# A change to a kernel

A Trainium2 kernel in raw Bass. Each change is traced through the code before it is run; then its result is given, and at the end why.

## The inputs

From the reference program:

~~~python
kernel_name = 'mk_flamingo_gated_d4_seqx_r4_c07a69'
~~~

The reference program's inputs, by name, type and shape:

~~~text
x: float32 [32, 112, 256]
ctx_1024: float32 [32, 375, 256]
mask_BxS2_bk0: bool [32, 375]
mask_BxSxS2_fk0: float32 [32, 112, 375]
mask_BxS2_bf1: bool [32, 375]
mask_BxSxS2_ik1: int32 [32, 112, 375]
g_xattn: float32 [4]
g_ffn: float32 [4]
L0_xattn_Wq: float32 [256, 256]
L0_xattn_bq: float32 [256]
L0_xattn_Wk: float32 [256, 256]
L0_xattn_bk: float32 [256]
L0_xattn_Wo: float32 [256, 256]
L0_xattn_bo: float32 [256]
L0_ffn_Wr: float32 [256, 8]
L0_ffn_norm_w: float32 [8, 256]
L0_ffn_Wg: float32 [8, 256, 512]
L0_ffn_Wu: float32 [8, 256, 512]
L0_ffn_Wd: float32 [8, 512, 256]
L0_ffn_f_norm: float32 [256]
L0_ffn_fWg: float32 [256, 128]
L0_ffn_fWu: float32 [256, 128]
L0_ffn_fWd: float32 [128, 256]
L1_ffn_ew: float32 [6, 3]
L1_ffn_act_w: float32 [6]
L1_ffn_We: float32 [20, 256, 256]
L1_ffn_be: float32 [20, 256]
L1_ffn_Wq: float32 [6, 256, 256]
L1_ffn_Wk: float32 [6, 256, 256]
L1_ffn_Wv: float32 [6, 256, 256]
L1_ffn_Wo: float32 [6, 256, 256]
L1_ffn_ln_g: float32 [256]
L1_ffn_ln_b: float32 [256]
L2_xattn_Wq: float32 [256, 256]
L2_xattn_bq: float32 [256]
L2_xattn_Wk: float32 [256, 256]
L2_xattn_bk: float32 [256]
L2_xattn_Wv: float32 [256, 256]
L2_xattn_bv: float32 [256]
L2_xattn_Wo: float32 [256, 256]
L2_xattn_bo: float32 [256]
L2_ffn_ternary_weight: int32 [256, 256]
L2_ffn_bias: float32 [256]
L2_ffn_act_scale: float32 []
L3_xattn_gamma: float32 [256]
L3_xattn_beta: float32 [256]
L3_ffn_router_w: float32 [8, 256]
L3_ffn_router_b: float32 [8]
L3_ffn_expert_weights: float32 [8, 256, 256]
~~~

## The kernel

This version passes the check below. Parts that the changes do not touch are left out, as marked.

~~~python
import concourse.bass as bass
from concourse import mybir
from itertools import count as counter
F32 = mybir.dt.float32
U32 = mybir.dt.uint32
I32 = mybir.dt.int32
U8 = mybir.dt.uint8
ALU = mybir.AluOpType
ACT = mybir.ActivationFunctionType
AX = mybir.AxisListType
B, S, D, L = 32, 112, 256, 375
P = 128
# ... lines 13 to 25 left out
def sb(nc, name, shape, dtype):
    return nc.alloc_sbuf_tensor(f"{name}_{next(SERIAL)}", shape, dtype)
# ... lines 28 to 128 left out
def first_attention(k, m):
    nc = k.nc
    CT, XR, AHEAD, LAG = 4, 4, 10, 3
    with nc.cleanup_on_exit():
# ... lines 133 to 152 left out
        add = sb(nc, "add", [S, 2, L], F32)
# ... lines 154 to 163 left out
        names = ("stats_done mean_done eps_added rstd_done normed bias_added xn_transposed xn_t_copied q_done q_copied qbk_copied mask_copied masks_done "
                 "scores_done logits_done probs_done probs_transposed probs_t_copied att_done att_copied out_done inv_done gain_done residual_done")
        s = {n: sem(nc, n) for n in names.split()}
        ctx_loaded = [sem(nc, f"ctx{j}_loaded") for j in range(NB)]
        with nc.Block() as block:
            @block.sync
            def _(sp):
# ... lines 171 to 175 left out
                for j in range(CT, B):
                    sp.wait_ge(s["scores_done"], j - CT + 1)
# ... lines 178 to 194 left out
            def _(pool):
                def norm_scale(g):
                    cut = slice(g * GROUP, (g + 1) * GROUP)
                    pool.wait_ge(s["mean_done"], (g + 1) * GROUP)
                    pool.tensor_scalar(var_eps[:, cut], mean_var[:, cut, 1], LN_EPS, None, ALU.add).then_inc(s["eps_added"], 1)
                    pool.wait_ge(s["eps_added"], g + 1)
                    pool.tensor_tensor(rstd[:, cut], var_eps[:, cut], k.neg_half[0:S, 0:GROUP], ALU.pow).then_inc(s["rstd_done"], 1)
# ... lines 202 to 212 left out
                def add_bias(j):
                    x = batch(k.x_sb, j)
                    pool.wait_ge(s["normed"], j + 1)
# ... lines 216 to 236 left out
            def _(dve):
                def statistics(j):
# ... lines 239 to 242 left out
                    dve.bn_stats(stats[:, j, :], batch(k.x_sb, j)).then_inc(s["stats_done"], 1)
                    dve.wait_ge(s["stats_done"], j + 1)
                    dve.bn_aggr(mean_var[:, j, :], stats[:, j, :]).then_inc(s["mean_done"], 1)
                def norm(j):
                    dve.wait_ge(s["rstd_done"], j // GROUP + 1)
                    dve.wait_ge(s["mean_done"], j + 1)
                    if j >= XR:
                        dve.wait_ge(s["xn_transposed"], j - XR + 1)
                    dve.tensor_scalar(xn[:, j % XR, :], batch(k.x_sb, j), mean_var[:, j, 0:1], rstd[:, j:j + 1], ALU.subtract, ALU.mult).then_inc(s["normed"], 1)
# ... lines 252 to 254 left out
                def mask_scores(j):
                    u, v = j % 2, j % LAG
                    dve.wait_ge(s["scores_done"], j + 1)
# ... lines 258 to 260 left out
                    dve.tensor_tensor_reduce(out=probs[:, v, :], in0=k.ps[0:S, SCORE + u, 0:L], in1=add[:, u, :], scale=1.0, scalar=BIG,
# ... lines 262 to 274 left out
                def out_statistics(j):
                    dve.wait_ge(s["residual_done"], j + 1)
                    dve.bn_stats(m.stats[:, j, :], batch(k.x_sb, j)).then_inc(m.s["stats_done"], 1)
                def out_mean(j):
                    dve.wait_ge(m.s["stats_done"], j + 1)
                    dve.bn_aggr(m.mean_var[:, j, :], m.stats[:, j, :]).then_inc(m.s["mean_done"], 1)
# ... lines 281 to 319 left out
            def _(act):
                def copy_xn(j):
                    u = j % 2
                    act.wait_ge(s["xn_transposed"], j + 1)
                    if j >= 2:
                        act.wait_ge(s["q_done"], j - 1)
                    act.activation(xn_t[:, u, :, :], k.ps[:, XNT, 0:DC * S].rearrange("p (c q) -> p c q", c=DC), ACT.Copy).then_inc(s["xn_t_copied"], 1)
                def copy_q(j):
                    u = j % 2
                    act.wait_ge(s["q_done"], j + 1)
                    if j >= 2:
                        act.wait_ge(s["scores_done"], j - 1)
                    for a in range(DC):
                        ins = act.activation(q_t[:, u, a, :], k.ps[:, Q, a * S:(a + 1) * S], ACT.Identity, bias=w.c0[:, a:a + 1])
                    ins.then_inc(s["q_copied"], 1)
                def exp(j):
                    v = j % LAG
                    act.wait_ge(s["logits_done"], j + 1)
                    act.activation(probs[:, v, :], probs[:, v, :], ACT.Exp, bias=neg_top[:, v:v + 1], scale=-1.0,
# ... lines 339 to 359 left out
                for j in range(B + LAG):
# ... lines 361 to 372 left out
                    if j == 20:
                        act.wait_ge(m.s["shared_loaded"], 80)
                        for c in range(DC):
                            act.activation(m.fwu[:, c, :], m.fwu[:, c, :], ACT.Copy, scale=m.f_norm[:, c:c + 1])
            @block.tensor
            def _(pe):
                def transpose_xn(j):
                    pe.wait_ge(s["normed"], j + 1)
                    if j:
                        pe.wait_ge(s["xn_t_copied"], j)
                    for c in range(DC):
                        mm = pe.transpose(k.ps[:, XNT, c * S:(c + 1) * S], xn[:, j % XR, c * P:(c + 1) * P], k.ident[0:S, 0:S])
                    mm.then_inc(s["xn_transposed"], 1)
                def project_q(j):
                    u = j % 2
                    pe.wait_ge(s["xn_t_copied"], j + 1)
# ... lines 389 to 397 left out
                def scores(j):
# ... lines 399 to 405 left out
                    mm.then_inc(s["scores_done"], 1)
# ... lines 407 to 452 left out
def masked_attention(k):
    nc = k.nc
    layer = 3
    SCALE = D ** -0.5
    MASKED = 9e15
    CT, MR, LAG, XR, AHEAD = 4, 3, 3, 4, 10
    mask_dram = k.inputs["mask_BxSxS2_ik1"]
    with nc.cleanup_on_exit():
        mask_in = sb(nc, "mask_in", [S, MR, 2, L], I32)
# ... lines 462 to 470 left out
        add = sb(nc, "add", [S, 2, L], F32)
# ... lines 472 to 485 left out
        names = ("rows_loaded rows_scaled stats_done mean_done eps_added rstd_done normed xn_transposed xn_t_copied scores_done masked_ready sized add_done "
                 "kept_done logits_done probs_done probs_transposed probs_t_copied att_done gain_done residual_done "
# ... lines 488 to 491 left out
        mask_loaded = [sem(nc, f"mask{j}_loaded") for j in range(MR)]
        with nc.Block() as block:
            @block.sync
            def _(sp):
                def load_masks(q):
                    if q >= MR:
                        sp.wait_ge(s["sized"], 2 * (q - MR + 1))
                    sp.dma_start(mask_in[:, q % MR, :, :], mask_dram[q, :, 0:2 * L].rearrange("s (u l) -> s u l", u=2)).then_inc(mask_loaded[q % MR], 16)
                def load_ctx_t(j):
                    if j >= CT:
                        sp.wait_ge(s["scores_done"], j - CT + 1)
# ... lines 503 to 510 left out
            def _(pool):
                def norm_scale(g):
                    cut = slice(g * GROUP, (g + 1) * GROUP)
                    pool.wait_ge(s["mean_done"], (g + 1) * GROUP)
                    pool.tensor_scalar(var_eps[:, cut], mean_var[:, cut, 1], LN_EPS, None, ALU.add).then_inc(s["eps_added"], 1)
                    pool.wait_ge(s["eps_added"], g + 1)
                    pool.tensor_tensor(rstd[:, cut], var_eps[:, cut], k.neg_half[0:S, 0:GROUP], ALU.pow).then_inc(s["rstd_done"], 1)
                def add_beta(j):
# ... lines 519 to 521 left out
                    pool.wait_ge(s["normed"], j + 1)
# ... lines 523 to 543 left out
            def _(dve):
                def statistics(j):
                    dve.bn_stats(stats[:, j, :], batch(k.x_sb, j)).then_inc(s["stats_done"], 1)
                    dve.wait_ge(s["stats_done"], j + 1)
                    dve.bn_aggr(mean_var[:, j, :], stats[:, j, :]).then_inc(s["mean_done"], 1)
                def norm(j):
                    dve.wait_ge(s["rstd_done"], j // GROUP + 1)
                    dve.wait_ge(s["mean_done"], j + 1)
                    if j >= XR:
                        dve.wait_ge(s["xn_transposed"], j - XR + 1)
                    dve.tensor_scalar(xn[:, j % XR, :], batch(k.x_sb, j), mean_var[:, j, 0:1], rstd[:, j:j + 1], ALU.subtract, ALU.mult).then_inc(s["normed"], 1)
                def mask_scores(j):
                    u, v = j % 2, j % LAG
                    dve.wait_ge(s["scores_done"], j + 1)
                    dve.wait_ge(s["add_done"], j + 1)
                    if j >= 2:
                        dve.wait_ge(s["logits_done"], j - 1)
                    dve.scalar_tensor_tensor(kept[:, u, :], add[:, u, :], 0.0, k.ps[0:S, SCORE + u, 0:L], ALU.is_equal, ALU.mult).then_inc(s["kept_done"], 1)
                    dve.wait_ge(s["kept_done"], j + 1)
                    if j >= LAG:
                        dve.wait_ge(s["probs_transposed"], j - LAG + 1)
                    dve.tensor_tensor_reduce(out=probs[:, v, :], in0=kept[:, u, :], in1=add[:, u, :], scale=1.0, scalar=BIG,
# ... lines 566 to 607 left out
            def _(act):
                def add_mask(j):
                    u = j % 2
                    act.wait_ge(mask_loaded[j // 2 % MR], 16 * (j // 2 // MR + 1))
                    act.activation(size[:, u, :], mask_in[:, j // 2 % MR, u, :], ACT.Abs).then_inc(s["sized"], 1)
# ... lines 613 to 615 left out
                    act.activation(add[:, u, :], size[:, u, :], ACT.Relu, bias=masked[:, :], scale=-MASKED).then_inc(s["add_done"], 1)
                def copy_xn(j):
                    u = j % 2
                    act.wait_ge(s["xn_transposed"], j + 1)
                    if j >= 2:
                        act.wait_ge(s["scores_done"], j - 1)
                    act.activation(xn_t[:, u, :, :], k.ps[:, XNT + u, 0:DC * S].rearrange("p (c q) -> p c q", c=DC), ACT.Copy,
                                   scale=-SCALE).then_inc(s["xn_t_copied"], 1)
                def exp(j):
                    v = j % LAG
                    act.wait_ge(s["logits_done"], j + 1)
                    act.activation(probs[:, v, :], probs[:, v, :], ACT.Exp, bias=neg_top[:, v:v + 1], scale=-1.0,
# ... lines 628 to 654 left out
            def _(pe):
                def transpose_xn(j):
                    u = j % 2
                    pe.wait_ge(s["normed"], j + 1)
                    if j >= 2:
                        pe.wait_ge(s["xn_t_copied"], j - 1)
                    for c in range(DC):
                        mm = pe.transpose(k.ps[:, XNT + u, c * S:(c + 1) * S], xn[:, j % XR, c * P:(c + 1) * P], k.ident[0:S, 0:S])
                    mm.then_inc(s["xn_transposed"], 1)
                def scores(j):
                    u = j % 2
                    pe.wait_ge(s["xn_t_copied"], j + 1)
                    pe.wait_ge(ctx_t_loaded[j % CT], 16 * (j // CT + 1))
                    if j >= 2:
                        pe.wait_ge(s["kept_done"], j - 1)
                    for c in range(DC):
                        mm = pe.matmul(k.ps[0:S, SCORE + u, 0:L], xn_t[:, u, c, :], ctx_t[:, j % CT, c, :], start=c == 0, stop=c == DC - 1)
                    mm.then_inc(s["scores_done"], 1)
# ... lines 673 to 710 left out
def mixture_weights(k, w):
# ... lines 712 to 733 left out
    names = "shared_loaded norms_loaded iota_ready tables_done gate_scaled up_scaled stats_done mean_done scale_step xr_scales_done r_invs_done"
    w.s = {n: sem(nc, n) for n in names.split()}
def token_scales(k, w, pool, g, part):
# ... lines 737 to 739 left out
    if part == 0:
        pool.wait_ge(s["mean_done"], (g + 1) * G)
# ... lines 742 to 752 left out
def route_tokens(k, w):
# ... lines 754 to 756 left out
    with nc.cleanup_on_exit():
# ... lines 758 to 784 left out
        names = ("normed transposed xt_copied logits_done logits_read exps_done best_found routes_done places_done places_read dve_step put_ready "
                 "gate_done gated_done up_done hidden_done down_done self_added added")
        s = {n: sem(nc, n) for n in names.split()}
        scattered = [sem(nc, f"scattered{g}") for g in range(GROUPS)]
        with nc.Block() as block:
# ... lines 790 to 809 left out
            def _(dve):
# ... lines 811 to 817 left out
                def normalise(g):
# ... lines 819 to 823 left out
                    for j in range(G):
                        x = g * G + j
                        dve.tensor_scalar(xr[:, g % 2, j, :], k.x_sb[:, x, :], w.mean_var[:, x, 0:1], w.xr_scale[:, x:x + 1],
                                          ALU.subtract, ALU.mult).then_inc(s["normed"], 1)
# ... lines 828 to 858 left out
                def find_rows(g):
                    dve.wait_ge(s["places_done"], g + 1)
                    place_ps = k.ps[0:S, PLACES, 0:G * E].rearrange("p (g e) -> p g e", g=G)
                    dve.tensor_scalar(late[:, :, :], place_ps, float(CAPACITY), None, ALU.is_ge)
# ... lines 863 to 894 left out
                def add_shared(g):
                    for j in range(G):
# ... lines 897 to 901 left out
                        dve.scalar_tensor_tensor(x, k.ps[0:S, DOWN + pair % 2, u * D:(u + 1) * D], shared_coef[:, j:j + 1], x,
                                                 ALU.mult, ALU.add).then_inc(s["added"], 1)
# ... lines 904 to 940 left out
            def _(pe):
                def transpose(g):
                    for q in range(4):
# ... lines 944 to 947 left out
                        for i in range(HJ):
                            if c == 0:
                                pe.wait_ge(s["normed"], G * g + h * HJ + i + 1)
# ... lines 951 to 981 left out
                def down(g):
                    for p in range(G // 2):
                        n = G // 2 * g + p
                        pe.wait_ge(s["hidden_done"], GH * g + 2 * p // HJ + 1)
                        if n >= 2:
                            pe.wait_ge(s["added"], 2 * (n - 1))
# ... lines 988 to 1002 left out
def run_experts(k, w):
# ... lines 1004 to 1006 left out
    with nc.cleanup_on_exit():
# ... lines 1008 to 1017 left out
        with nc.Block() as block:
# ... lines 1019 to 1031 left out
            def _(act):
                def copy_rows(u):
# ... lines 1034 to 1038 left out
                    for c in range(DC):
                        ins = act.activation(rows_t[:, u % 2, c, :], k.ps[:, RT + c, :], ACT.Copy, scale=w.norm[:, u // UNITS_E, c:c + 1])
# ... lines 1041 to 1052 left out
                    if u >= 2:
                        dve.wait_ge(rows_out[u - 2], 16)
                    for b in range(2):
                        dve.wait_ge(s["down_done"], 2 * u + b + 1)
                        dve.tensor_copy(out[:, u % 2, 2 * b:2 * b + 2, :], k.ps[:, DOWN + b, :].rearrange("p (t d) -> p t d", t=2)).then_inc(s["out_copied"], 1)
                for n in range(N * FC):
                    u, f = divmod(n, FC)
                    dve.wait_ge(s["gated_done"], n + 1)
                    dve.wait_ge(s["up_done"], n + 1)
                    if u >= 2 and f == 0:
                        dve.wait_ge(s["down_done"], 2 * (u - 1))
                    dve.tensor_tensor(hidden[:, u % 2, f, :], gated[:, n % 2, :], k.ps[:, UP + n % 2, :], ALU.mult).then_inc(s["hidden_done"], 1)
                    if f == 1 and u:
                        copy_out(u - 1)
                copy_out(N - 1)
            @block.tensor
            def _(pe):
                def transpose(u):
                    pe.wait_ge(rows_in[u], 16)
                    if u:
                        pe.wait_ge(s["rows_copied"], u)
                    for c in range(DC):
                        for t in range(TILES):
                            mm = pe.transpose(k.ps[:, RT + c, t * P:(t + 1) * P], rows[:, u % 2, t, c * P:(c + 1) * P], k.ident[:, :])
                    mm.then_inc(s["transposed"], 1)
                def down(u):
                    for t in range(TILES):
                        if t % 2 == 0 and u:
                            pe.wait_ge(s["out_copied"], 2 * (u - 1) + t // 2 + 1)
                        for f in range(FC):
                            if t == 0:
                                pe.wait_ge(s["hidden_done"], u * FC + f + 1)
                            mm = pe.matmul(k.ps[:, DOWN + t // 2, t % 2 * D:(t % 2 + 1) * D], hidden[:, u % 2, f, t * P:(t + 1) * P],
                                           w.wd[:, u // UNITS_E, f, :], start=f == 0, stop=f == FC - 1)
                        if t % 2:
                            mm.then_inc(s["down_done"], 1)
                transpose(0)
                for n in range(N * FC):
                    u, f = divmod(n, FC)
                    e = u // UNITS_E
                    if f == 0:
                        pe.wait_ge(w.expert_loaded[e], 48)
                        pe.wait_ge(s["rows_copied"], u + 1)
                    if n >= 2:
                        pe.wait_ge(s["gated_done"], n - 1)
                    for c in range(DC):
                        mm = pe.matmul(k.ps[:, GATE + n % 2, :], w.wg[:, e, c, f * P:(f + 1) * P], rows_t[:, u % 2, c, :], start=c == 0, stop=c == DC - 1)
                    mm.then_inc(s["gate_done"], 1)
                    if n >= 2:
                        pe.wait_ge(s["hidden_done"], n - 1)
                    for c in range(DC):
                        mm = pe.matmul(k.ps[:, UP + n % 2, :], w.wu[:, e, c, f * P:(f + 1) * P], rows_t[:, u % 2, c, :], start=c == 0, stop=c == DC - 1)
                    mm.then_inc(s["up_done"], 1)
                    if f == 0 and u:
                        down(u - 1)
                    if f == 1 and u + 1 < N:
                        transpose(u + 1)
                down(N - 1)
# ... lines 1111 to 1116 stand in the diff
    group_of = [g for g, (j0, j1) in enumerate(GROUPS) for _ in range(j0, j1)]
    mask_dram = k.inputs["mask_BxSxS2_fk0"]
    with nc.cleanup_on_exit():
        mask_in = sb(nc, "mask_in", [S, MR, 2, L], F32)
# ... lines 1121 to 1126 stand in the diff
        rstd = sb(nc, "rstd", [S, B], F32)
        xn = sb(nc, "xn", [S, XR, D], F32)
        xn_t = sb(nc, "xn_t", [P, 2, DC, S], F32)
        keep = sb(nc, "keep", [S, 2, L], F32)
        add = sb(nc, "add", [S, 2, L], F32)
        kept = sb(nc, "kept", [S, 2, L], F32)
        probs = sb(nc, "probs", [S, LAG, L], F32)
        neg_top = sb(nc, "neg_top", [S, LAG], F32)
        row_sum = sb(nc, "row_sum", [S, B], F32)
# ... lines 1136 to 1142 stand in the diff
        ctx_loaded = [sem(nc, f"ctx{j}_loaded") for j in range(NB)]
        ctx_t_loaded = [sem(nc, f"ctx_t{j}_loaded") for j in range(CT)]
        mask_loaded = [sem(nc, f"mask{j}_loaded") for j in range(MR)]
        with nc.Block() as block:
            @block.sync
# ... lines 1148 to 1154 stand in the diff
                    if j >= CT:
                        sp.wait_ge(s["scores_done"], j - CT + 1)
                    sp.dma_start(ctx_t[:, j % CT, :, :], k.ctx_t_dram[j]).then_inc(ctx_t_loaded[j % CT], 16)
                def load_ctx(j):
                    sp.wait_ge(s["att_done"], j - NB + 1)
                    sp.dma_start(k.ctx_sb[:, j % NB, :, :], k.inputs["ctx_1024"][j % B]).then_inc(ctx_loaded[j % NB], 16)
                for j in range(B + NB):
                    if j % 2 == 0 and j < B:
                        load_masks(j // 2)
                    if j < B:
                        load_ctx_t(j)
                    if j >= NB:
                        load_ctx(j)
                for j in range(NB):
                    sp.wait_ge(ctx_loaded[j], 16 * (B // NB))
            @block.gpsimd
            def _(pool):
                def fetch(j):
                    if j >= FR:
                        pool.wait_ge(s["added"], TOP_K * (j - FR + 1))
                    for r in range(TOP_K):
                        pool.indirect_dma_start(fetched[:, j % FR, r, :], None, k.outputs[:, :],
                                                bass.IndirectOffsetOnAxis(ap=w.fetch_at[:, r, j:j + 1], axis=0)).then_inc(fetch_loaded[j % FR], 16)
                def norm_scale(g):
                    j0, j1 = GROUPS[g]
                    cut = slice(j0, j1)
                    pool.wait_ge(s["mean_done"], j1)
# ... lines 1182 to 1199 stand in the diff
                norm_scale(2)
# ... lines 1201 to 1208 stand in the diff
                        fetch(j + FETCH_LEAD)
            @block.vector
            def _(dve):
                def add_fetched(j):
                    x = batch(k.x_sb, j)
                    dve.wait_ge(fetch_loaded[j % FR], 16 * TOP_K * (j // FR + 1))
                    for r in range(TOP_K):
                        if r:
                            dve.wait_ge(s["added"], TOP_K * j + r)
                        dve.scalar_tensor_tensor(x, fetched[:, j % FR, r, :], w.coef[:, r, j:j + 1], x, ALU.mult, ALU.add).then_inc(s["added"], 1)
                def statistics(j):
                    dve.wait_ge(s["added"], TOP_K * (j + 1))
                    dve.bn_stats(stats[:, j, :], batch(k.x_sb, j)).then_inc(s["stats_done"], 1)
                    dve.wait_ge(s["stats_done"], j + 1)
                    dve.bn_aggr(mean_var[:, j, :], stats[:, j, :]).then_inc(s["mean_done"], 1)
                def norm(j):
                    dve.wait_ge(s["rstd_done"], group_of[j] + 1)
                    dve.wait_ge(s["mean_done"], j + 1)
                    if j >= XR:
                        dve.wait_ge(s["xn_transposed"], j - XR + 1)
                    dve.tensor_scalar(xn[:, j % XR, :], batch(k.x_sb, j), mean_var[:, j, 0:1], rstd[:, j:j + 1], ALU.subtract, ALU.mult).then_inc(s["normed"], 1)
                def mask_scores(j):
                    u, v = j % 2, j % LAG
                    dve.wait_ge(s["scores_done"], j + 1)
                    dve.wait_ge(s["keep_done"], j + 1)
                    if j >= 2:
                        dve.wait_ge(s["logits_done"], j - 1)
                    dve.scalar_tensor_tensor(kept[:, u, :], k.ps[0:S, SCORE + u, 0:L], -1.0, keep[:, u, :], ALU.add, ALU.mult).then_inc(s["kept_done"], 1)
                    dve.wait_ge(s["kept_done"], j + 1)
                    dve.wait_ge(s["add_done"], j + 1)
                    if j >= LAG:
                        dve.wait_ge(s["probs_transposed"], j - LAG + 1)
                    dve.tensor_tensor_reduce(out=probs[:, v, :], in0=kept[:, u, :], in1=add[:, u, :], scale=1.0, scalar=BIG,
                                             op0=ALU.add, op1=ALU.min, accum_out=neg_top[:, v:v + 1]).then_inc(s["logits_done"], 1)
                def row_gain(j):
                    cut = slice(j, j + 1)
                    dve.wait_ge(s["probs_done"], j + 1)
                    dve.tensor_scalar(row_sum[:, cut], row_sum[:, cut], 1e-30, None, ALU.max).then_inc(s["sum_cut"], 1)
                    dve.wait_ge(s["sum_cut"], j + 1)
                    dve.reciprocal(gain[:, cut], row_sum[:, cut]).then_inc(s["gain_done"], 1)
                def residual(j):
                    x = batch(k.x_sb, j)
# ... lines 1251 to 1257 stand in the diff
                    if j == 1:
                        norm(0)
                for j in range(1, XR):
                    norm(j)
                for j in range(4, ADD_LEAD):
                    add_fetched(j)
                    statistics(j)
                for j in range(B + LAG + 1):
                    if j < B:
                        mask_scores(j)
                    if 0 <= j - LAG + 1 < B:
                        row_gain(j - LAG + 1)
                    if 0 <= j - LAG < B:
                        residual(j - LAG)
                    if j + XR < B:
                        norm(j + XR)
                    if j + ADD_LEAD < B:
                        add_fetched(j + ADD_LEAD)
                        statistics(j + ADD_LEAD)
            @block.scalar
            def _(act):
                def add_mask(j):
                    u = j % 2
                    act.wait_ge(mask_loaded[j // 2 % MR], 16 * (j // 2 // MR + 1))
# ... lines 1282 to 1287 stand in the diff
                    if j >= 2:
                        act.wait_ge(s["scores_done"], j - 1)
                    act.activation(xn_t[:, u, :, :], k.ps[:, XNT + u, 0:DC * S].rearrange("p (c q) -> p c q", c=DC), ACT.Copy,
                                   scale=-SCALE).then_inc(s["xn_t_copied"], 1)
                def exp(j):
                    v = j % LAG
                    act.wait_ge(s["logits_done"], j + 1)
                    act.activation(probs[:, v, :], probs[:, v, :], ACT.Exp, bias=neg_top[:, v:v + 1], scale=-1.0,
                                   accum_out=row_sum[:, j:j + 1]).then_inc(s["probs_done"], 1)
                def copy_probs_t(j):
                    u = j % 2
                    act.wait_ge(s["probs_transposed"], j + 1)
                    if j >= 2:
# ... lines 1301 to 1308 stand in the diff
                        copy_xn(j + 1)
                    if 0 <= j - 2 < B:
# ... lines 1311 to 1316 stand in the diff
            def _(pe):
                def transpose_xn(j):
                    u = j % 2
                    pe.wait_ge(s["normed"], j + 1)
                    if j >= 2:
                        pe.wait_ge(s["xn_t_copied"], j - 1)
                    for c in range(DC):
                        mm = pe.transpose(k.ps[:, XNT + u, c * S:(c + 1) * S], xn[:, j % XR, c * P:(c + 1) * P], k.ident[0:S, 0:S])
                    mm.then_inc(s["xn_transposed"], 1)
                def scores(j):
                    u = j % 2
                    pe.wait_ge(s["xn_t_copied"], j + 1)
                    pe.wait_ge(ctx_t_loaded[j % CT], 16 * (j // CT + 1))
                    if j >= 2:
                        pe.wait_ge(s["kept_done"], j - 1)
                    for c in range(DC):
                        mm = pe.matmul(k.ps[0:S, SCORE + u, 0:L], xn_t[:, u, c, :], ctx_t[:, j % CT, c, :], start=c == 0, stop=c == DC - 1)
                    mm.then_inc(s["scores_done"], 1)
                def transpose_probs(j):
                    u = j % 2
                    pe.wait_ge(s["probs_done"], j + 1)
                    if j >= 2:
                        pe.wait_ge(s["probs_t_copied"], j - 1)
                    for r in range(KC):
                        mm = pe.transpose(k.ps[0:KR, PT + u, r * S:(r + 1) * S], probs[:, j % LAG, r:L:KC], k.ident[0:S, 0:S])
                    mm.then_inc(s["probs_transposed"], 1)
                def attend(j):
                    u = j % 2
                    if j >= NB:
                        pe.wait_ge(ctx_loaded[j % NB], 16 * (j // NB))
                    pe.wait_ge(s["probs_t_copied"], j + 1)
                    if j >= 2:
                        pe.wait_ge(s["residual_done"], j - 1)
                    for r in range(KC):
                        mm = pe.matmul(k.ps[0:S, OUT + u, 0:D], probs_t[:, u, r, :], k.ctx_sb[0:KR, j % NB, r, :], start=r == 0, stop=r == KC - 1)
                    mm.then_inc(s["att_done"], 1)
                transpose_xn(0)
                for j in range(B + LAG):
                    if j + 1 < B:
                        transpose_xn(j + 1)
                    if 0 <= j - 2 < B:
                        transpose_probs(j - 2)
                    if j < B:
                        scores(j)
                    if 0 <= j - 2 < B:
                        attend(j - 2)
def mixture_of_experts(k, w):
    nc = k.nc
    with nc.cleanup_on_exit():
        w.wg = sb(nc, "wg", [P, E, DC, F], F32)
        w.wu = sb(nc, "wu", [P, E, DC, F], F32)
        w.wd = sb(nc, "wd", [P, E, FC, D], F32)
        w.expert_loaded = [sem(nc, f"expert{e}_loaded") for e in range(E)]
        route_tokens(k, w)
        run_experts(k, w)
NODES, HEADS, HD = 6, 8, D // 8
EDGES = 20
PAIR = 2
# ... lines 1375 to 1387 left out
def searched_weights(k, w):
# ... lines 1389 to 1391 left out
    with nc.cleanup_on_exit():
# ... lines 1393 to 1412 left out
        with nc.Block() as block:
# ... lines 1414 to 1424 left out
            def _(act):
# ... lines 1426 to 1431 left out
                for c in range(NODES):
                    act.wait_ge(node_loaded[c], 112)
                    act.activation(w.wq[:, c, :, :], we[:, c % RING, 0, :, :], ACT.Copy, scale=ew[:, 3 * c:3 * c + 1])
                    act.activation(w.wo[:, c, :, :], w.wo[:, c, :, :], ACT.Copy, scale=act_w[:, c:c + 1]).then_inc(wo_scaled, 1)
# ... lines 1436 to 1507 left out
def searched_network(k):
    nc = k.nc
    edges = searched_edges()
    with nc.cleanup_on_exit():
# ... lines 1512 to 1561 left out
        names = ("stats_done mean_done eps_added rstd_done normed in_stats_done in_mean_done in_eps_added in_rstd_done in_normed "
                 "input_transposed input_copied qh_done kh_done v_done qh_copied kh_copied v_copied scores_done top_done diff_done "
# ... lines 1564 to 1566 left out
        with nc.Block() as block:
            @block.gpsimd
            def _(pool):
# ... lines 1570 to 1601 left out
                pool.wait_ge(s["mean_done"], NB)
                pool.tensor_scalar(var_eps[:, :], mean_var[:, :, 1], LN_EPS, None, ALU.add).then_inc(s["eps_added"], 1)
                pool.wait_ge(s["eps_added"], 1)
                pool.tensor_tensor(rstd[:, :], var_eps[:, :], k.neg_half[0:S, 0:NB], ALU.pow).then_inc(s["rstd_done"], 1)
# ... lines 1606 to 1611 left out
            def _(dve):
                for j in range(NB):
                    dve.bn_stats(stats[:, j, :], batch(k.x_sb, j)).then_inc(s["stats_done"], 1)
                for j in range(NB):
                    dve.wait_ge(s["stats_done"], j + 1)
                    dve.bn_aggr(mean_var[:, j, :], stats[:, j, :]).then_inc(s["mean_done"], 1)
                dve.wait_ge(s["mean_done"], NB)
                dve.wait_ge(s["rstd_done"], 1)
                for j in range(NB):
                    dve.tensor_scalar(first_input(j // PAIR)[:, j % PAIR, :], batch(k.x_sb, j), mean_var[:, j, 0:1], rstd[:, j:j + 1],
                                      ALU.subtract, ALU.mult).then_inc(s["normed"], 1)
# ... lines 1623 to 1627 left out
                def subtract_top(m):
                    scores = k.ps[0:S, SCORE:SCORE + 4, 0:PAIR * HQ * S].rearrange("p r (g t) -> p r g t", t=S)
                    dve.wait_ge(s["scores_done"], m + 1)
# ... lines 1631 to 1680 left out
            def _(act):
# ... lines 1682 to 1691 left out
                def with_bias(out, bank, bias, c):
                    for a in range(DC):
                        ins = act.activation(out[:, a, :], k.ps[:, bank, a * PS:(a + 1) * PS], ACT.Identity, bias=bias[:, c, a:a + 1])
                    return ins
                def copy_qk(m):
                    c = place(m)[1]
                    act.wait_ge(s["kh_done"], m + 1)
                    if m:
                        act.wait_ge(s["scores_done"], m)
# ... lines 1701 to 1719 left out
                def exp(m):
                    act.wait_ge(s["diff_done"], m + 1)
                    act.activation(probs[:, m % 2, :, :, :], probs[:, m % 2, :, :, :], ACT.Exp, scale=HD ** -0.5).then_inc(s["probs_done"], 1)
# ... lines 1723 to 1741 left out
            def _(pe):
                def transpose_input(g):
                    if g < STREAMS:
                        pe.wait_ge(s["normed"], PAIR * (g + 1))
# ... lines 1746 to 1811 left out
                def scores(m):
# ... lines 1813 to 1825 left out
                    mm.then_inc(s["scores_done"], 1)
# ... lines 1827 to 1941 left out
def many_headed_attention(k):
    nc = k.nc
    with nc.cleanup_on_exit():
# ... lines 1945 to 1965 left out
        add = sb(nc, "add", [S, 2, L], F32)
# ... lines 1967 to 1976 left out
        names = ("stats_done mean_done eps_added rstd_done normed bias_added mask_copied masks_done xn_transposed xn_t_copied q_done q_masked "
                 "k_done k_copied v01_done v01_copied v2_done v2_copied scores_done logits_done probs_done head_transposed even_copied odd_copied "
                 " att_done raw_copied raw_transposed inv_done att_normed att_transposed att_t_copied out_done residual_done")
        s = {n: sem(nc, n) for n in names.split()}
        with nc.Block() as block:
# ... lines 1982 to 1987 left out
            def _(pool):
                pool.wait_ge(w.pad_loaded, 16)
                for j in range(B):
                    u = j % 2
                    x = batch(k.x_sb, j)
                    pool.wait_ge(s["mean_done"], j + 1)
                    pool.tensor_scalar(var_eps[:, u:u + 1], mean_var[:, u, 1:2], LN_EPS, None, ALU.add).then_inc(s["eps_added"], 1)
                    pool.wait_ge(s["eps_added"], j + 1)
                    pool.tensor_tensor(rstd[:, u:u + 1], var_eps[:, u:u + 1], k.neg_half[0:S, 0:1], ALU.pow).then_inc(s["rstd_done"], 1)
                    pool.wait_ge(s["rstd_done"], j + 1)
                    if j >= 2:
                        pool.wait_ge(s["xn_transposed"], j - 1)
                    pool.tensor_scalar(xn[:, u, :], x, mean_var[:, u, 0:1], rstd[:, u:u + 1], ALU.subtract, ALU.mult).then_inc(s["normed"], 1)
# ... lines 2001 to 2007 left out
            def _(dve):
                def statistics(j):
                    if j >= 2:
                        dve.wait_ge(s["normed"], j - 1)
                    dve.bn_stats(stats[:, j % 2, :], batch(k.x_sb, j)).then_inc(s["stats_done"], 1)
                    dve.wait_ge(s["stats_done"], j + 1)
                    dve.bn_aggr(mean_var[:, j % 2, :], stats[:, j % 2, :]).then_inc(s["mean_done"], 1)
# ... lines 2015 to 2020 left out
                def mask_scores(n):
                    j, u = n // UNITS, n % 3
                    dve.wait_ge(s["scores_done"], n + 1)
# ... lines 2024 to 2026 left out
                    for h in range(UNIT):
                        dve.tensor_tensor_reduce(out=probs[:, u, h, :], in0=k.ps[0:S, SCORE + h, 0:L], in1=add[:, j % 2, :], scale=1.0, scalar=BIG,
# ... lines 2029 to 2073 left out
            def _(act):
                def exp(n, half):
                    u = n % 3
                    for h in range(2 * half, 2 * half + 2):
                        act.wait_ge(s["logits_done"], UNIT * n + h + 1)
                        act.activation(probs[:, u, h, :], probs[:, u, h, :], ACT.Exp, bias=neg_top[:, u, h:h + 1], scale=-1.0).then_inc(s["probs_done"], 1)
# ... lines 2080 to 2084 left out
                def copy_xn(j):
                    act.wait_ge(s["xn_transposed"], j + 1)
                    act.activation(xn_t[:, :, :], k.ps[:, SMALL, D:D + DC * S].rearrange("p (a t) -> p a t", a=DC), ACT.Copy).then_inc(s["xn_t_copied"], 1)
                def copy_k(j, a):
                    act.wait_ge(s["k_done"], DC * j + a + 1)
                    act.activation(k_t[:, j % 2, a, :], k.ps[:, SMALL, 0:L], ACT.Identity, bias=w.bk[:, a:a + 1]).then_inc(s["k_copied"], 1)
# ... lines 2091 to 2095 left out
                def copy_v2(j):
                    act.wait_ge(s["v2_done"], j + 1)
                    if j + 1 < B:
                        act.wait_ge(s["xn_transposed"], j + 2)
# ... lines 2100 to 2131 left out
            def _(pe):
                def scores(n):
# ... lines 2134 to 2142 left out
                    mm.then_inc(s["scores_done"], 1)
# ... lines 2144 to 2179 left out
                def transpose_xn(j):
                    pe.wait_ge(s["normed"], j + 1)
                    for a in range(DC):
                        mm = pe.transpose(k.ps[:, SMALL, D + a * S:D + (a + 1) * S], xn[:, j % 2, a * P:(a + 1) * P], k.ident[0:S, 0:S])
                    mm.then_inc(s["xn_transposed"], 1)
                def project_k(j, a):
                    if a == 0:
                        pe.wait_ge(w.ctx_t_loaded[j % 2], 16 * (j // 2 + 1))
                        pe.wait_ge(s["xn_t_copied"], j + 1)
# ... lines 2189 to 2254 left out
def ternary_layer(k):
    nc = k.nc
    PAIRS = B // 2
    AHEAD = 6
    GROUPS = ((0, 2), (2, 6), (6, 11), (11, 16))
    XT, OUT, OUTS, W = 0, 2, 4, 7
    with nc.cleanup_on_exit():
        names = ("weights_loaded rows_loaded shifted scale_cut inverted weights_transposed weights_copied stats_done mean_done eps_added "
                 "rstd_done scales_done shifts_done normed clipped rounded transposed copied masked guarded out_done residual_done")
# ... lines 2264 to 2267 left out
        bias = sb(nc, "bias", [1, 2 * D], F32)
        scale = sb(nc, "scale", [P, 1], F32)
# ... lines 2270 to 2281 left out
        with nc.Block() as block:
            @block.sync
            def _(sp):
                sp.dma_start(ternary_i[:, :, :], k.inputs["L2_ffn_ternary_weight"]).then_inc(s["weights_loaded"], 16)
                sp.dma_start(scale[:, :], row(k.inputs["L2_ffn_act_scale"]).partition_broadcast(P)).then_inc(s["rows_loaded"], 16)
                for u in range(2):
                    sp.dma_start(bias[:, u * D:(u + 1) * D], row(k.inputs["L2_ffn_bias"])).then_inc(s["rows_loaded"], 16)
            @block.gpsimd
            def _(pool):
                for g, (p0, p1) in enumerate(GROUPS):
                    cut = slice(2 * p0, 2 * p1)
                    pool.wait_ge(s["mean_done"], 2 * p1)
                    pool.tensor_scalar(var_eps[:, cut], mean_var[:, cut, 1], LN_EPS, None, ALU.add).then_inc(s["eps_added"], 1)
                    pool.wait_ge(s["eps_added"], g + 1)
                    pool.tensor_tensor(rstd[:, cut], var_eps[:, cut], k.neg_half[0:S, 0:2 * (p1 - p0)], ALU.pow).then_inc(s["rstd_done"], 1)
                    pool.wait_ge(s["rstd_done"], g + 1)
# ... lines 2298 to 2305 left out
            def _(act):
                def normalise(p):
# ... lines 2308 to 2310 left out
                    for u in range(2):
                        j = 2 * p + u
                        ins = act.activation(normal[:, p % 4, u, :], k.x_sb[:, j, :], ACT.Identity, bias=shift[:, j:j + 1], scale=gain[:, j:j + 1])
                    ins.then_inc(s["normed"], 1)
                def copy(p):
# ... lines 2316 to 2318 left out
                    act.activation(steps_t[:, p % 3, :], k.ps[:, XT + p % 2, 0:2 * DC * S], ACT.Copy, scale=scale[:, :]).then_inc(s["copied"], 1)
                pipeline(PAIRS, [(normalise, 0), (copy, 2)])
            @block.vector
            def _(dve):
                def statistics(p):
                    for j in (2 * p, 2 * p + 1):
                        dve.bn_stats(stats[:, j, :], k.x_sb[:, j, :]).then_inc(s["stats_done"], 1)
                def means(p):
                    for j in (2 * p, 2 * p + 1):
                        dve.wait_ge(s["stats_done"], j + 1)
                        dve.bn_aggr(mean_var[:, j, :], stats[:, j, :]).then_inc(s["mean_done"], 1)
                def clip(p):
                    t = normal[:, p % 4, :, :]
                    dve.wait_ge(s["normed"], p + 1)
# ... lines 2333 to 2356 left out
                dve.tensor_scalar(scale[:, :], scale[:, :], 1e-5, None, ALU.max).then_inc(s["scale_cut"], 1)
                dve.wait_ge(s["scale_cut"], 1)
                dve.reciprocal(inv_scale[:, :], scale[:, :]).then_inc(s["inverted"], 1)
# ... lines 2360 to 2383 left out
            def _(pe):
# ... lines 2385 to 2398 left out
                def add_bias(p):
# ... lines 2400 to 2403 left out
                    pe.matmul(k.ps[0:S, OUT + p % OUTS, :], k.ones[0:1, 0:S], bias[:, :], start=True, stop=False)
# ... lines 2405 to 2416 left out
def routed_layer(k):
    nc = k.nc
    with nc.cleanup_on_exit():
# ... lines 2420 to 2476 left out
        names = ("stats_done mean_done eps_added rstd_done normed transposed xt_copied logits_done exps_ready exps_done dve_step "
                 "best_found weights_done experts_done added")
        s = {n: sem(nc, n) for n in names.split()}
        with nc.Block() as block:
            @block.sync
            def _(sp):
                for j in range(0, B, 2):
                    sp.wait_ge(s["added"], E3 * (j + 2))
                    sp.dma_start(k.out[j:j + 2].rearrange("b s d -> s b d"), k.x_sb[:, j:j + 2, :]).then_inc(k.stored, 16)
            @block.gpsimd
            def _(pool):
                for g in range(HALVES):
                    cut = slice(g * BODY, (g + 1) * BODY)
                    pool.wait_ge(s["mean_done"], BODY * (g + 1))
                    pool.tensor_scalar(var_eps[:, cut], mean_var[:, cut, 1], LN_EPS, None, ALU.add).then_inc(s["eps_added"], 1)
                    pool.wait_ge(s["eps_added"], g + 1)
                    pool.tensor_tensor(rstd[:, cut], var_eps[:, cut], k.neg_half[0:S, 0:BODY], ALU.pow).then_inc(s["rstd_done"], 1)
            @block.vector
            def _(dve):
# ... lines 2496 to 2502 left out
                def statistics(j):
                    dve.bn_stats(stats[:, j, :], batch(k.x_sb, j)).then_inc(s["stats_done"], 1)
                    if j:
                        dve.wait_ge(s["stats_done"], j)
                        dve.bn_aggr(mean_var[:, j - 1, :], stats[:, j - 1, :]).then_inc(s["mean_done"], 1)
                def last_mean(j):
                    dve.wait_ge(s["stats_done"], j + 1)
                    dve.bn_aggr(mean_var[:, j, :], stats[:, j, :]).then_inc(s["mean_done"], 1)
                def norm(j):
                    dve.wait_ge(s["rstd_done"], j // BODY + 1)
                    dve.wait_ge(s["mean_done"], j + 1)
                    if j >= 2:
                        dve.wait_ge(s["transposed"], j - 1)
                    dve.tensor_scalar(xn[:, j % 2, :], batch(k.x_sb, j), mean_var[:, j, 0:1], rstd[:, j:j + 1], ALU.subtract, ALU.mult).then_inc(s["normed"], 1)
# ... lines 2517 to 2550 left out
                def scale(g):
# ... lines 2552 to 2559 left out
                def add_experts(j):
                    for e in range(0, E3, TWO):
                        for t in range(TWO):
                            for u in range(2):
# ... lines 2564 to 2567 left out
                                if n >= 2:
                                    dve.wait_ge(s["added"], n - 1)
                                at = (j // 2 * (E3 // TWO) + e // TWO) * 2 + u
                                dve.scalar_tensor_tensor(x, k.ps[0:S, Y + at % YB, t * D:(t + 1) * D], weight[:, j + u, e + t:e + t + 1], x,
                                                         ALU.mult, ALU.add).then_inc(s["added"], 1)
# ... lines 2573 to 2583 left out
                scale(0)
                dve.wait_ge(s["weights_done"], 1)
                for j in range(0, BODY, 2):
                    add_experts(j)
                    if j < 4:
                        for i in range(BODY + 4 * j, BODY + 4 * j + 8):
                            dve.bn_stats(stats[:, i, :], batch(k.x_sb, i)).then_inc(s["stats_done"], 1)
                        for i in range(BODY + 4 * j, BODY + 4 * j + 8):
                            dve.wait_ge(s["stats_done"], i + 1)
                            dve.bn_aggr(mean_var[:, i, :], stats[:, i, :]).then_inc(s["mean_done"], 1)
# ... lines 2594 to 2605 left out
                    elif j == 14:
                        scale(1)
# ... lines 2608 to 2620 left out
            def _(pe):
                def transpose(j):
                    pe.wait_ge(s["normed"], j + 1)
# ... lines 2624 to 2636 left out
                def experts(j):
                    for e in range(0, E3, TWO):
                        for u in range(2):
                            at = (j // 2 * (E3 // TWO) + e // TWO) * 2 + u
                            if at >= YB:
                                before = at - YB
                                pair, w = divmod(before, E3)
                                pe.wait_ge(s["added"], pair * E3 * 2 + (w // 2 * TWO + TWO - 1) * 2 + w % 2 + 1)
# ... lines 2645 to 2665 left out
def build(nc, k):
    k.nc = nc
    with nc.cleanup_on_exit(), nc.allow_non_contiguous_dma(reason="bias vectors as columns"):
# ... lines 2669 to 2750 left out
~~~

## The check

Each version is built for the chip and then run in the instruction-level simulator with its race detector on. The run must end, and the outputs must be finite and agree with the reference within bounds. A version can fail by a data race, a semaphore race, a deadlock, NaN or inf, wrong values, a read of memory that it has not written, or a refusal by the build. The simulator fills memory that was never written with NaN and refuses most reads of bytes that still belong to an earlier tile.

## Change 1, to the kernel above

~~~diff
--- before.py
+++ after.py
@@ -1111,6 +1111,7 @@
 def gathered_attention(k, w):
     nc = k.nc
     SCALE = D ** -0.5
+    STEEP = 1e7
     CT, MR, LAG, XR, FR = 4, 3, 3, 4, 5
     ADD_LEAD, FETCH_LEAD = 9, 12
     GROUPS = ((0, 1), (1, 4)) + tuple((j, j + 4) for j in range(4, B, 4))
@@ -1121,6 +1122,7 @@
         ctx_t = sb(nc, "ctx_t", [P, CT, DC, L], F32)
         fetched = sb(nc, "fetched", [S, FR, TOP_K, D], F32)
         minus_one = sb(nc, "minus_one", [S, 1], F32)
+        one = sb(nc, "one", [S, 1], F32)
         stats = sb(nc, "stats", [S, B, 6], F32)
         mean_var = sb(nc, "mean_var", [S, B, 2], F32)
         var_eps = sb(nc, "var_eps", [S, B], F32)
@@ -1136,7 +1138,7 @@
         probs_t = sb(nc, "probs_t", [KR, 2, KC, S], F32)
         gain = sb(nc, "gain", [S, B], F32)
         XNT, SCORE, PT, OUT = 0, 2, 4, 6
-        names = ("one_ready added stats_done mean_done eps_added rstd_done normed xn_transposed xn_t_copied scores_done keep_done add_done "
+        names = ("ones_ready added stats_done mean_done eps_added rstd_done normed xn_transposed xn_t_copied scores_done keep_done add_done "
                  "kept_done logits_done probs_done probs_transposed probs_t_copied att_done sum_cut gain_done residual_done")
         s = {n: sem(nc, n) for n in names.split()}
         fetch_loaded = [sem(nc, f"fetch{j}_loaded") for j in range(FR)]
@@ -1148,7 +1150,6 @@
             def _(sp):
                 def load_masks(q):
                     if q >= MR:
-                        sp.wait_ge(s["keep_done"], 2 * (q - MR + 1))
                         sp.wait_ge(s["add_done"], 2 * (q - MR + 1))
                     sp.dma_start(mask_in[:, q % MR, :, :], mask_dram[q, :, 0:2 * L].rearrange("s (u l) -> s u l", u=2)).then_inc(mask_loaded[q % MR], 16)
                 def load_ctx_t(j):
@@ -1182,18 +1183,11 @@
                     pool.tensor_scalar(var_eps[:, cut], mean_var[:, cut, 1], LN_EPS, None, ALU.add).then_inc(s["eps_added"], 1)
                     pool.wait_ge(s["eps_added"], g + 1)
                     pool.tensor_tensor(rstd[:, cut], var_eps[:, cut], k.neg_half[0:S, 0:j1 - j0], ALU.pow).then_inc(s["rstd_done"], 1)
-                def keep_mask(j):
-                    u = j % 2
-                    pool.wait_ge(mask_loaded[j // 2 % MR], 16 * (j // 2 // MR + 1))
-                    if j >= 2:
-                        pool.wait_ge(s["kept_done"], j - 1)
-                    pool.tensor_scalar(keep[:, u, :], mask_in[:, j // 2 % MR, u, :], -1.0, None, ALU.is_ge).then_inc(s["keep_done"], 1)
                 fetch(0)
                 fetch(1)
                 norm_scale(0)
                 fetch(2)
                 fetch(3)
-                keep_mask(0)
                 norm_scale(1)
                 for j in range(4, 8):
                     fetch(j)
@@ -1201,8 +1195,6 @@
                 for j in range(8, FETCH_LEAD):
                     fetch(j)
                 for j in range(B):
-                    if j + 1 < B:
-                        keep_mask(j + 1)
                     if j % 4 == 3 and j + 5 < B:
                         norm_scale(group_of[j + 5])
                     if j + FETCH_LEAD < B:
@@ -1251,7 +1243,8 @@
                     dve.wait_ge(s["gain_done"], j + 1)
                     dve.wait_ge(s["att_done"], j + 1)
                     dve.scalar_tensor_tensor(x, k.ps[0:S, OUT + j % 2, 0:D], gain[:, j:j + 1], x, ALU.mult, ALU.add).then_inc(s["residual_done"], 1)
-                dve.memset(minus_one[:, :], -1.0).then_inc(s["one_ready"], 1)
+                dve.memset(minus_one[:, :], -1.0).then_inc(s["ones_ready"], 1)
+                dve.memset(one[:, :], 1.0).then_inc(s["ones_ready"], 1)
                 for j in range(4):
                     add_fetched(j)
                     statistics(j)
@@ -1282,6 +1275,12 @@
                     if j >= 2:
                         act.wait_ge(s["logits_done"], j - 1)
                     act.activation(add[:, u, :], mask_in[:, j // 2 % MR, u, :], ACT.Relu, bias=minus_one[:, :], scale=-1.0).then_inc(s["add_done"], 1)
+                def keep_mask(j):
+                    u = j % 2
+                    act.wait_ge(s["add_done"], j + 1)
+                    if j >= 2:
+                        act.wait_ge(s["kept_done"], j - 1)
+                    act.activation(keep[:, u, :], add[:, u, :], ACT.Relu, bias=one[:, :], scale=-STEEP).then_inc(s["keep_done"], 1)
                 def copy_xn(j):
                     u = j % 2
                     act.wait_ge(s["xn_transposed"], j + 1)
@@ -1301,8 +1300,9 @@
                         act.wait_ge(s["att_done"], j - 1)
                     act.activation(probs_t[:, u, :, :], k.ps[0:KR, PT + u, 0:KC * S].rearrange("p (c q) -> p c q", c=KC), ACT.Copy,
                                    scale=k.tg[0:KR, 1:2]).then_inc(s["probs_t_copied"], 1)
-                act.wait_ge(s["one_ready"], 1)
+                act.wait_ge(s["ones_ready"], 2)
                 add_mask(0)
+                keep_mask(0)
                 copy_xn(0)
                 for j in range(B + LAG):
                     if j + 1 < B:
@@ -1311,6 +1311,7 @@
                         copy_probs_t(j - 2)
                     if j + 1 < B:
                         add_mask(j + 1)
+                        keep_mask(j + 1)
                     if j < B:
                         exp(j)
             @block.tensor
~~~

### Trace

1. The diff, hunk by hunk.
 - `STEEP = 1e7`: a new Python constant.
 - `one`: a new SBUF tensor [S, 1] F32, 4 bytes per partition.
 - `one_ready` becomes `ones_ready` in `names`.
 - `load_masks`: drops the wait on `keep_done`, keeps the one on `add_done`; guards `mask_in`.
 - gpsimd: `keep_mask` and its two calls go; with them go waits on `mask_loaded` and `kept_done`.
 - vector: two memsets, each raising `ones_ready` by 1.
 - scalar: new `keep_mask(j)` reads `add` and `one`, writes `keep`, raises `keep_done`; called after each `add_mask`.
 - scalar: the opening wait becomes `ones_ready` >= 2.

2. Names and constants. Does any use of `one_ready` survive? The diff shows the name in three places (`names`, the memset, the scalar wait), all renamed. `one` is written by `dve.memset(one[:, :], 1.0)` before its first read, because ACT holds at `act.wait_ge(s["ones_ready"], 2)`. The only increments are the two memsets, +1 each, so 2 means both have completed. `minus_one` is covered by the same wait.

3. Operand legality. The new activation reads `add` in SBUF F32, takes `bias=one[:, :]` as a [112, 1] pointer, an immediate scale and writes `keep` in SBUF. All start at partition 0 with 112 partitions and 375 columns. `add_mask` has the identical form with `minus_one`. SBUF grows by one tiny tensor; no space question arises from the printed lines.

4. Values. The old `keep` was `mask >= -1` as 1.0 or 0.0. The new one is Relu(1 - 1e7 * add), with add = Relu(-mask - 1).
 - mask >= -1: add = 0, so 1 - 0 gives exactly 1.
 - mask < -1: the nearest fp32 below -1 is -1 - 2^-23, giving add = 1.19e-7. The subtraction is exact. 1e7 * 1.19e-7 = 1.19, and 1 - 1.19 is negative, so keep = 0.
 Could some input fall between 0 and 1? None: add is either 0 or at least 1.19e-7, above 1/STEEP = 1e-7. The Trainium skill's ScalarE page says the affine is one fused fp32 multiply-add before the function, and Relu has a 1-ulp budget, so no intermediate value is expected. A very large negative mask overflows toward minus infinity before Relu, which still clamps to 0. The mask distribution is not printed, but no finite value gives a fractional result.

5. `add` read after write on ACT. `add_mask(j)` ends with `.then_inc(s["add_done"], 1)`, and `keep_mask(j)` opens with `act.wait_ge(s["add_done"], j + 1)`. ACT alone raises `add_done`, once per j. At j = 0 it waits for 1, at 15 for 16, at 31 for 32. Same-engine visibility is thus closed by a semaphore, not by queue order.

6. `add` overwritten while `keep_mask` still reads it? Slot u = j % 2 is rewritten by `add_mask(j + 2)`, which waits `logits_done` >= j + 1, meaning the reduce of batch j has completed. On DVE that reduce waits `kept_done` >= j + 1, and the kept instruction of j waited `keep_done` >= j + 1. So `keep_mask(j)` has finished reading. For j = 0: `add_mask(2)` needs logits 1, which needs kept 1, which needs keep 1. Closed by that chain.

7. `keep` overwritten while DVE reads it? `keep_mask(j)` for j >= 2 waits `kept_done` >= j - 1. The last reader of the slot is batch j - 2, whose increment makes the count j - 1. For j = 2 that is 1; for j = 31 that is 30, after batch 29, the same odd slot. The reader waits `keep_done` >= j + 1, raised only by ACT now, so the write precedes the read.

8. `mask_in` without the `keep_done` wait. The sole remaining reader is `add_mask`. `load_masks(3)` writes slot 0, holding pair 0 (batches 0 and 1), and waits `add_done` >= 2, both reads done. `load_masks(15)` waits 2 * 13 = 26: batches 24 and 25, pair 12, slot 0. That matches. The removed pool read is the reason the other wait is no longer needed. `mask_loaded[q % 3]` has one load in flight at a time, because the next load waits for an `add_done` that itself follows the wait for the previous load. No semaphore race there.

9. Deadlock. ACT trip j runs `copy_xn(j+1)`, `copy_probs_t(j-2)`, `add_mask(j+1)`, `keep_mask(j+1)`, `exp(j)`. `keep_mask(j+1)` waits `kept_done` >= j, while `add_mask(j+1)` just before waits `logits_done` >= j, which implies it. Nothing external is added to ACT's own blocking.
 On the DVE side, kept of j now needs ACT trip j - 1. That trip needs `copy_xn(j)` (`xn_transposed` j + 1, `scores_done` j - 1) and `copy_probs_t(j-3)`. On PE these come from `transpose_xn(j)` and `transpose_probs(j-3)`, both in trip j - 1, ahead of `scores(j-1)`. PE needs the kept count of j only at `scores(j+2)`. So no path from that kept instruction leads back to its own `keep_mask`.
 First trips: `add_mask(0)` and `keep_mask(0)` wait for mask 0 and the memsets only; `keep_mask(1)` has no `kept_done` wait. Last: ACT trip 30 makes `keep_mask(31)`; later trips skip by `j + 1 < B`, leaving `keep_done` at 32 as DVE needs.

10. Pool with `keep_mask` gone. The lost waits, `mask_loaded` and `kept_done`, let Pool run ahead. Does it overwrite anything early? `fetch(j)` still waits `added` >= TOP_K * (j - 4), the last reader of slot j % 5. `norm_scale` waits `mean_done` >= j1, and its `var_eps` and `rstd` columns are separate for each group. In trip 3, `norm_scale(3)` needs `mean_done` 12, with batches up to 11 already fetched; DVE reaches `statistics(11)` in its trip 2, needing norms only up to 6, from groups 0 to 2. No stall. Pool's remaining operations do not touch `keep` or `mask_in`.

11. Neighbours of the second memset. It writes only `one`, which no later DVE instruction reads, so the following `add_fetched(0)` is unaffected.

12. Weighing. No fault was met. The riskiest new access is ACT's read of `add` in `keep_mask(j)` against the later overwrite by `add_mask(j+2)`; it is closed by `act.wait_ge(s["logits_done"], j - 1)` in `add_mask` together with DVE's wait on `keep_done`. The numerical step is exact for fp32 because 1e7 exceeds 2^23. The version is expected to pass.

Verdict before the run: it passes the check (chance of passing: 94 in 100).

### Result

The version passed the check. It also gave the right result on a Trainium2 chip.

## Why change 1 passed

A near version produced NaN or inf:

~~~text
NonfiniteError: dt.float32@add_255_set:[[750, 112], [1, 375]]_scaled_and_biased has 38528 nonfinite elements, 91.73333333333333%
~~~

From that version to this one:

~~~diff
--- before.py
+++ after.py
@@ -1112,5 +1112,5 @@
     nc = k.nc
     SCALE = D ** -0.5
-    STEEP = 1e30
+    STEEP = 1e7
     CT, MR, LAG, XR, FR = 4, 3, 3, 4, 5
     ADD_LEAD, FETCH_LEAD = 9, 12
~~~

The tightest place is `act.activation(keep[:, u, :], add[:, u, :], ACT.Relu, bias=one[:, :], scale=-STEEP)`. The Trainium skill gives the operation as `func(scale * in + bias)`, with the affine in fp32 before the function, so `STEEP` must lie between two limits.

It must be large enough that every positive `add` is cut to 0. `add` is `Relu(-mask - 1)`, and its smallest positive fp32 value is about 1.19e-7. Times 1e7 that is about 1.19, above 1, so `keep` is 0; where `add` is 0, `keep` is 1.

It must also be small enough that the affine stays finite. The fp32 limit is about 3.4e38, so 1e7 allows `add` up to about 3.4e31, while 1e30 allows only about 3.4e8.

The near version differs only in `STEEP = 1e30`. Its message names `add` "scaled_and_biased" with 38528 nonfinite elements, and 38528 / (112 x 375) is 91.73%. So most entries of that slot were too large for 1e30, though Relu would follow. The rule that the affine value itself must be finite comes from the message. `STEEP = 1e7` keeps it finite for these masks.

The removed wait on `keep_done` in `load_masks` is safe because `add_mask` is now the only printed reader of `mask_in`.

The trace in hindsight. Step 4 decided it, but covered only the lower limit. It dismissed the upper one: "A very large negative mask overflows toward minus infinity before Relu, which still clamps to 0." The near run shows that such an overflow fails the check before any clamp counts. At 1e7 it would begin at an `add` of about 3.4e31, and the pass shows that these inputs stay below that.

Step 12 therefore named the `add` overwrite as the main risk and left out the overflow, although its ordering argument holds. In step 4, deriving "no intermediate value" from Relu's 1-ulp budget was a guess, which the fp32 spacing below -1 made unnecessary.

The result settles the mask range only for the test's inputs. The chip's result for 1e30 is not run.

To carry over. When a comparison becomes a steep Relu, check the constant from both sides: the smallest positive input times it must reach 1, and the largest input times it must stay finite in the affine, before the function clamps.
